# A change to a kernel

A Trainium2 kernel in Tile for eight cores. Each change is traced through the code before it is run; then its result is given, and at the end why.

## The inputs

From the reference program:

~~~python
kernel_name = 'mk_prb_d1_jaxref_r4_6cadab'
~~~

The reference program's inputs, by name, type and shape, before any split over the cores:

~~~text
L0_attn_x: bfloat16 [4, 1024, 512]
L0_attn_Wq_down: bfloat16 [512, 192]
L0_attn_q_norm_w: bfloat16 [192]
L0_attn_Wq_up: bfloat16 [192, 2048]
L0_attn_Wq_pe: bfloat16 [192, 1024]
L0_attn_Wkv_down: bfloat16 [512, 128]
L0_attn_kv_norm_w: bfloat16 [128]
L0_attn_Wkv_up: bfloat16 [128, 2048]
L0_attn_Wk_pe: bfloat16 [512, 64]
L0_attn_k_pe_norm_w: bfloat16 [64]
L0_attn_Wo: bfloat16 [2048, 512]
L0_ffn_weight: bfloat16 [512, 512]
L0_ffn_rram_variation: bfloat16 [512, 512]
~~~

## The kernel

This version passes the check below. Lines that stand in the diff are not repeated here, as marked.

~~~python
import ml_dtypes
# ... lines 2 to 112 stand in the diff
            else:
                nc.scalar.activation(o, i, AF.Copy, scale=scale)
        def dve_copy(o, i, scale=None):
            if scale is None:
                nc.vector.tensor_copy(o, i)
            else:
                nc.vector.tensor_scalar(o, i, scale, None, ALU.mult)
        cnt = [0]
# ... lines 121 to 302 stand in the diff
            else:
                P = pdg[dgc[0] % NDG]
# ... lines 305 to 319 stand in the diff
            for e in range(2):
                pv4 = po[e][:, 0:258].rearrange("p (b c) -> p b c", c=129)
                r = r_all[:, j, 4 * g + 2 * e:4 * g + 2 * e + 2]
                nc.vector.reciprocal(r, pv4[:, :, 128])
                nc.vector.tensor_tensor(on[:, 2 * e:2 * e + 2, :], pv4[:, :, 0:128], r.unsqueeze(2).to_broadcast([128, 2, 128]), ALU.mult)
            return on
        def otrans(on):
            pt = psG.tile([128, 4, 128], BF16, name="pt", tag="g")
            for hh in range(4):
                nc.tensor.transpose(pt[:, hh, :], on[:, hh, :], ident[:])
            oT = ap_.tile([128, 4, 128], BF16, name="oT", tag="oT", bufs=4)
            ev(oT[:], pt[:])
# ... lines 332 to 360 stand in the diff
        pend = []
# ... lines 362 to 384 stand in the diff
                jj, gg, onn = pend.pop(0)
                oT = otrans(onn)
                if gg == 0:
                    pms[jj] = psG.tile([128, 512], F32, name="pm", tag="g")
                oproj(jj, gg, oT, pms[jj])
                if gg == 3:
                    finish(jj, pms.pop(jj))
~~~

## The check

Each version is built for the chip and then run in the instruction-level simulator with its race detector on. The run must end, and the outputs must be finite and agree with the reference within bounds. A version can fail by a data race, a semaphore race, a deadlock, NaN or inf, wrong values, a read of memory that it has not written, or a refusal by the build. The simulator fills memory that was never written with NaN and refuses most reads of bytes that still belong to an earlier tile. Tile gives a tile its slot at its first write; tiles of one tag take their slots in the order in which the code first writes them, while other ready work may be reordered; a deadlock over slots is found when the kernel is built.

## Change 1, to the kernel above

~~~diff
--- before.py
+++ after.py
@@ -2,111 +2,133 @@
 import numpy as np
 import concourse.bass as bass
 from concourse import mybir
+from concourse.libnrt import PhysicalAddress, get_dma_mask_from_physical, logical_to_physical_core_id
 F32 = mybir.dt.float32
 BF16 = mybir.dt.bfloat16
 AF = mybir.ActivationFunctionType
 ALU = mybir.AluOpType
+POOL = mybir.EngineType.Pool
 T = 1024
 D = 512
 H = 16
 SCALE = (128 + 64) ** (-0.5)
 def input_shard_spec():
-    return {"L0_attn_x": (("core_a", "core_b"), None, None)}
+    all8 = ("core_a", "core_b", "hbm")
+    return {
+        "L0_attn_x": (("core_a", "core_b"), None, None),
+        "L0_attn_Wq_up": (None, all8),
+        "L0_attn_Wo": (all8, None),
+        "L0_ffn_weight": (all8, None),
+        "L0_ffn_rram_variation": (all8, None),
+    }
 def _tables():
     inv = (1.0 / np.float32(10000.0) ** (np.arange(0, 64, 2, dtype=np.float32) / np.float32(64))).astype(np.float32)
     pos = np.arange(T, dtype=np.float32)
     fr = np.outer(pos, inv).astype(np.float32)
     emb = np.concatenate([fr, fr], axis=-1)
     cos, sin = np.cos(emb).astype(np.float32), np.sin(emb).astype(np.float32)
-    cosn = cos.reshape(8, 128, 64).transpose(1, 0, 2)
     sgn = np.concatenate([-np.ones(32), np.ones(32)]).astype(np.float32)
-    sinn = (sin * sgn).reshape(8, 128, 64).transpose(1, 0, 2)
-    nat = np.concatenate([cosn.reshape(128, 512), sinn.reshape(128, 512)], axis=1).astype(np.float32)
+    nat = np.zeros((2, 128, 2, 4, 64), np.float32)
     csq = np.zeros((2, 128, 512), np.float32)
-    mask = np.zeros((2, 128, 64), np.float32)
+    mask = np.zeros((2, 128, 2, 64), np.float32)
     for h in range(2):
         p = np.array([256 * j + 128 * b + 64 * h + r for j in range(4) for b in range(2) for r in range(64)])
         csq[h, :64] = cos[p].T
         csq[h, 64:] = sin[p].T
-        mask[h] = (np.arange(128)[:, None] <= np.arange(64)[None, :] + 64 * h).astype(np.float32)
-    return nat.astype(ml_dtypes.bfloat16), csq, mask.astype(ml_dtypes.bfloat16), np.eye(128).astype(ml_dtypes.bfloat16)
+        nat[h, :, 0] = cos[p].reshape(4, 128, 64).transpose(1, 0, 2)
+        nat[h, :, 1] = (sin * sgn)[p].reshape(4, 128, 64).transpose(1, 0, 2)
+        tri = (np.arange(64)[:, None] <= np.arange(64)[None, :]).astype(np.float32)
+        for b in range(2):
+            mask[h, 64 * b:64 * b + 64, b] = tri
+            mask[h, 64 * (1 - b):64 * (1 - b) + 64, b] = float(h)
+    bf = ml_dtypes.bfloat16
+    return nat.reshape(2, 128, 512), csq, mask.reshape(2, 128, 128).astype(bf), np.eye(128).astype(bf)
+def route(arm, rank):
+    lg = arm.logical - arm.logical % 8 + rank
+    phys = logical_to_physical_core_id(lg, arm.node_id_4, trn_type="TRN2")
+    pa = PhysicalAddress.from_phys(phys)
+    return pa, get_dma_mask_from_physical(int(arm) % 128, phys)
+def engines(mask, first, n):
+    es = [e for e in range(16) if mask >> e & 1]
+    return sum(1 << e for e in es[first:first + n])
 def kernel(tc, ins, outs):
+    from contextlib import ExitStack
     nc = tc.nc
-    x = ins["L0_attn_x"]
     out = outs[0]
     nat_np, csq_np, mask_np, id_np = _tables()
-    nat_d = nc.inline_tensor(nat_np, name="rope_nat")
+    nat_d = nc.inline_tensor(nat_np, name="rope_keys")
     csq_d = nc.inline_tensor(csq_np, name="rope_own")
     mask_d = nc.inline_tensor(mask_np, name="cmask")
     id_d = nc.inline_tensor(id_np, name="ident")
-    half = nc.sync.partition_id() % 2
     nc.scalar.preload_act_table_set("natural_log_exp_and_others")
-    from contextlib import ExitStack
     with ExitStack() as es:
         cp = es.enter_context(tc.sbuf_pool(name="const", bufs=1))
         ep = es.enter_context(tc.sbuf_pool(name="early", bufs=1))
         ap_ = es.enter_context(tc.sbuf_pool(name="attn", bufs=1))
         psS = es.enter_context(tc.psum_pool(name="psS", bufs=2))
         psG = es.enter_context(tc.psum_pool(name="psG", bufs=4))
-        xnat = ep.tile([128, 8, 512], BF16, name="xnat")
+        recv = cp.tile([128, 4, 256], BF16, name="recv")
+        wqaG = cp.tile([128, 8, 512], BF16, name="wqaG")
+        woG = cp.tile([128, 8, 1280], BF16, name="woG")
+        every = [cp.tile([128, 8, 512], BF16, name=f"every{j}") for j in range(4)]
+        for j, e in enumerate(every):
+            (nc.gpsimd if j == 3 else nc.vector).memset(e[:], 0.0)
+        cc = es.enter_context(tc.collective(
+            replica_groups=[list(range(8))],
+            shared_outs=[recv[:], wqaG[:], woG[:]] + [e[:] for e in every], sems=7))
+        body(nc, tc, cc, ins, out, cp, ep, ap_, psS, psG, recv, wqaG, woG, every, nat_d, csq_d, mask_d, id_d)
+def body(nc, tc, cc, ins, out, cp, ep, ap_, psS, psG, recv, wqaG, woG, every, nat_d, csq_d, mask_d, id_d):
+        s_kv, s_wqa, s_wo, *s_out = cc.sems
+        x = ins["L0_attn_x"]
+        pid = nc.sync.partition_id()
+        half = pid % 2
         xown = cp.tile([128, 4, 512], BF16, name="xown")
         wd = ep.tile([128, 4, 384], BF16, name="wd")
-        wkv = ep.tile([128, 2048], BF16, name="wkv")
-        wqup = ep.tile([128, 2, 2048], BF16, name="wqup", tag="bigw", bufs=2)
+        wkv = ep.tile([128, 2, 128], BF16, name="wkv")
+        wqup = ep.tile([128, 2, 256], BF16, name="wqup")
+        wo = ep.tile([128, 2, 512], BF16, name="wo")
+        fw = ep.tile([64, 512], BF16, name="fw")
+        fr = ep.tile([64, 512], BF16, name="fr")
         wper = ep.tile([128, 2, 16, 64], BF16, name="wper")
         wpe = cp.tile([128, 2, 16, 2, 64], BF16, name="wpe")
         ident = cp.tile([128, 128], BF16, name="ident")
-        maskt = cp.tile([128, 64], BF16, name="maskt")
+        maskt = cp.tile([128, 2, 64], BF16, name="maskt")
         csq = cp.tile([128, 512], F32, name="csq")
-        nat = ep.tile([128, 2, 8, 64], BF16, name="nat")
+        nat = ep.tile([128, 2, 4, 64], F32, name="nat")
         qnw = cp.tile([128, 2], BF16, name="qnw")
         kvw = cp.tile([128, 1], BF16, name="kvw")
         kpw = cp.tile([128, 64], BF16, name="kpw")
         qnwf = cp.tile([128, 2], F32, name="qnwf")
         kvwf = cp.tile([128, 1], F32, name="kvwf")
-        xb = x[0].rearrange("(i p) d -> p i d", p=128)
-        xo = x[0].rearrange("(j b h r) d -> b h r j d", b=2, h=2, r=64)
-        nc.gpsimd.memset(wqup[64:128, 1, :], 0.0)
+        eps = cp.tile([128, 2], F32, name="eps")
+        nc.gpsimd.memset(eps[:, 0:1], 1e-5)
+        nc.gpsimd.memset(eps[:, 1:2], 1e-6)
+        nc.vector.memset(wqup[64:128, 1, :], 0.0)
         nc.gpsimd.memset(wper[64:128, 1, :, :], 0.0)
         nc.gpsimd.memset(qnw[:], 0.0)
+        xo = x[0].rearrange("(j b h r) d -> b h r j d", b=2, h=2, r=64)
         nc.scalar.dma_start(ident[:], id_d[:, :])
-        for q in range(4):
-            nc.sync.dma_start(xnat[:, 2 * q:2 * q + 2, :], xb[:, 2 * q:2 * q + 2, :])
-            if q == 0:
-                nc.scalar.dma_start(wd[:, :, 0:128], ins["L0_attn_Wkv_down"].rearrange("(k p) n -> p k n", p=128))
-                nc.scalar.dma_start(wd[:, :, 128:192], ins["L0_attn_Wk_pe"].rearrange("(k p) n -> p k n", p=128))
-        for b2 in range(2):
-            nc.sync.dma_start(xown[64 * b2:64 * b2 + 64, :, :], xo[b2, bass.ds(half, 1)].squeeze(0))
+        nc.scalar.dma_start(wqup[:, 0, :], ins["L0_attn_Wq_up"][0:128, :])
+        nc.scalar.dma_start(wqup[0:64, 1, :], ins["L0_attn_Wq_up"][128:192, :])
+        nc.sync.dma_start(wkv[:], ins["L0_attn_Wkv_up"].rearrange("c (a r d) -> r c a d", a=2, r=8)[bass.ds(pid, 1)].squeeze(0))
+        for q in range(2):
+            for b2 in range(2):
+                nc.sync.dma_start(xown[64 * b2:64 * b2 + 64, 2 * q:2 * q + 2, :], xo[b2, bass.ds(half, 1), :, 2 * q:2 * q + 2].squeeze(0))
+        nc.scalar.dma_start(wd[:, :, 0:128], ins["L0_attn_Wkv_down"].rearrange("(k p) n -> p k n", p=128))
+        nc.scalar.dma_start(wd[:, :, 128:192], ins["L0_attn_Wk_pe"].rearrange("(k p) n -> p k n", p=128))
+        nc.scalar.dma_start(wd[:, :, 192:384], ins["L0_attn_Wq_down"].rearrange("(k p) n -> p k n", p=128))
         nc.gpsimd.dma_start(kpw[:], ins["L0_attn_k_pe_norm_w"][:].unsqueeze(0).to_broadcast([128, 64]))
-        nc.sync.dma_start(wkv[:], ins["L0_attn_Wkv_up"][:, :])
-        nc.scalar.dma_start(wd[:, :, 192:384], ins["L0_attn_Wq_down"].rearrange("(k p) n -> p k n", p=128))
         nc.gpsimd.dma_start(kvw[:], ins["L0_attn_kv_norm_w"][:].unsqueeze(1))
         nc.gpsimd.dma_start(qnw[:, 0:1], ins["L0_attn_q_norm_w"][0:128].unsqueeze(1))
         nc.gpsimd.dma_start(qnw[0:64, 1:2], ins["L0_attn_q_norm_w"][128:192].unsqueeze(1))
-        nc.sync.dma_start(nat[:], nat_d[:, :].rearrange("p (a i d) -> p a i d", a=2, d=64))
-        nc.sync.dma_start(wqup[:, 0, :], ins["L0_attn_Wq_up"][0:128, :])
-        nc.sync.dma_start(wqup[0:64, 1, :], ins["L0_attn_Wq_up"][128:192, :])
+        nc.sync.dma_start(nat[:], nat_d[bass.ds(half, 1)].squeeze(0).rearrange("p (a i d) -> p a i d", a=2, d=64))
+        nc.sync.dma_start(wo[:], ins["L0_attn_Wo"].rearrange("(h p) n -> p h n", p=128))
+        nc.sync.dma_start(fw[:], ins["L0_ffn_weight"][:, :])
+        nc.sync.dma_start(fr[:], ins["L0_ffn_rram_variation"][:, :])
         nc.sync.dma_start(wper[:, 0], ins["L0_attn_Wq_pe"][0:128, :].rearrange("p (h d) -> p h d", d=64))
         nc.sync.dma_start(wper[0:64, 1], ins["L0_attn_Wq_pe"][128:192, :].rearrange("p (h d) -> p h d", d=64))
         nc.sync.dma_start(csq[:], csq_d[bass.ds(half, 1)].squeeze(0))
-        nc.sync.dma_start(maskt[:], mask_d[bass.ds(half, 1)].squeeze(0))
-        for dd in range(2):
-            nc.gpsimd.tensor_copy(wpe[:, :, :, dd, :], wper[:])
-        wo_r = ins["L0_attn_Wo"].rearrange("(h p) n -> p h n", p=128)
-        wos = []
-        for hf in range(2):
-            w = ep.tile([128, 8, 512], BF16, name="wo", tag="bigw", bufs=2)
-            nc.sync.dma_start(w[:], wo_r[:, 8 * hf:8 * hf + 8, :])
-            wos.append(w)
-        fw = ep.tile([128, 4, 512], BF16, name="fw")
-        fr = ep.tile([128, 4, 512], BF16, name="fr")
-        nc.sync.dma_start(fw[:], ins["L0_ffn_weight"].rearrange("(k p) n -> p k n", p=128))
-        nc.sync.dma_start(fr[:], ins["L0_ffn_rram_variation"].rearrange("(k p) n -> p k n", p=128))
-        nc.vector.tensor_copy(qnwf[:], qnw[:])
-        nc.vector.tensor_copy(kvwf[:], kvw[:])
-        eps = cp.tile([128, 2], F32, name="eps")
-        nc.gpsimd.memset(eps[:, 0:1], 1e-5)
-        nc.gpsimd.memset(eps[:, 1:2], 1e-6)
+        nc.sync.dma_start(maskt[:], mask_d[bass.ds(half, 1)].squeeze(0).rearrange("p (a d) -> p a d", a=2))
         def act_copy(o, i, scale=None):
             if scale is None:
                 nc.scalar.copy(o, i)
@@ -121,182 +143,177 @@
         def ev(o, i, scale=None):
             cnt[0] += 1
             (act_copy if cnt[0] % 2 else dve_copy)(o, i, scale)
-        ckvT = cp.tile([128, 1024], BF16, name="ckvT")
-        kpeT = cp.tile([128, 1024], BF16, name="kpeT")
+        wkT = ep.tile([128, 2, 128], BF16, name="wkT")
+        wqT = ep.tile([128, 4, 128], BF16, name="wqT")
+        pt = psG.tile([128, 4, 128], BF16, name="pt", tag="g")
+        for i in range(2):
+            nc.tensor.transpose(pt[:, i, :], wkv[:, i, :], ident[:])
+        act_copy(wkT[:], pt[:, 0:2, :])
+        pt = psG.tile([128, 4, 128], BF16, name="pt", tag="g")
+        for c in range(2):
+            for i in range(2):
+                nc.tensor.transpose(pt[:, 2 * c + i, :], wqup[:, c, 128 * i:128 * i + 128], ident[:])
+        dve_copy(wqT[:], pt[:])
+        pw = psG.tile([128, 512], F32, name="pw", tag="g")
+        for i in range(4):
+            nc.tensor.matmul(pw[:, 128 * i:128 * i + 128], wqT[:, i, :], wkT[:, 0, :], start=(i == 0), stop=(i == 3))
+        wqaS = ep.tile([128, 512], BF16, name="wqaS")
+        act_copy(wqaS[:], pw[:])
+        cc.remote_dma_broadcast_einops(wqaG[:], wqaS[:], remote_sem=s_wqa, repeat="R p f -> S p R f")
+        cc.wait_inc(s_wqa, 16, acquire=[wqaG[:]])
+        ckvT = cp.tile([128, 4, 2, 128], BF16, name="ckvT")
+        kpeT = cp.tile([128, 4, 2, 128], BF16, name="kpeT")
         cqT = cp.tile([128, 2, 512], BF16, name="cqT")
-        ckv1 = cp.tile([128, 8, 130], BF16, name="ckv1")
-        kn = ep.tile([128, 8, 64], F32, name="kn")
-        nc.gpsimd.memset(ckv1[:, :, 128:130], 1.0)
-        mv = ep.tile([128, 12, 2], F32, name="mv")
-        rst = ep.tile([128, 12], F32, name="rst")
-        ss = ep.tile([128, 24], F32, name="ss")
-        nc.gpsimd.memset(ss[:], 1.0)
-        rs2 = ep.tile([128, 24], F32, name="rs2")
+        ckv1 = cp.tile([128, 4, 2, 130], BF16, name="ckv1")
+        kn = ep.tile([128, 4, 64], F32, name="kn")
+        stg = ep.tile([128, 4, 256], BF16, name="stg")
+        nc.gpsimd.memset(ckv1[:, :, :, 128:130], 1.0)
+        mv = ep.tile([128, 4, 2], F32, name="mv")
+        lt = ep.tile([128, 4], F32, name="lt")
+        rst = ep.tile([128, 4], F32, name="rst")
+        ss = ep.tile([128, 4, 3], F32, name="ss")
+        lt2 = ep.tile([128, 4, 3], F32, name="lt2")
+        rs2 = ep.tile([128, 4, 3], F32, name="rs2")
         cqn = ep.tile([128, 4, 256], BF16, name="cqn")
-        nc.gpsimd.memset(cqn[:], 0.0)
-        def ln_pair(src, t0, tag):
-            for t in (0, 1):
+        nc.gpsimd.memset(cqn[:, :, 192:256], 0.0)
+        t1 = ep.tile([128, 4, 64], F32, name="t1")
+        t2 = ep.tile([128, 4, 64], F32, name="t2")
+        kr = stg[:, :, 128:256]
+        pds = []
+        for q in range(2):
+            js = slice(2 * q, 2 * q + 2)
+            for j in (2 * q, 2 * q + 1):
                 st = ep.tile([128, 6], F32, name="st", tag="st", bufs=4)
-                nc.vector.bn_stats(st[:], src[:, t, :])
-                nc.vector.bn_aggr(mv[:, t0 + t, :], st[:])
-            lt = ep.tile([128, 2], F32, name="lt", tag="lt", bufs=4)
-            nc.scalar.activation(lt[:], mv[:, t0:t0 + 2, 1], AF.Ln, bias=eps[:, 0:1])
-            nc.scalar.activation(rst[:, t0:t0 + 2], lt[:], AF.Exp, scale=-0.5)
-        def xt_tile(src, t0):
-            xn = ep.tile([128, 512], BF16, name="xn", tag="xn", bufs=3)
-            nc.vector.tensor_scalar(xn[:], src, mv[:, t0, 0:1], rst[:, t0:t0 + 1], ALU.subtract, ALU.mult)
-            pt = psG.tile([128, 4, 128], BF16, name="pt", tag="g")
-            for k in range(4):
-                nc.tensor.transpose(pt[:, k, :], xn[:, 128 * k:128 * k + 128], ident[:])
-            xT = ep.tile([128, 4, 128], BF16, name="xT", tag="xT", bufs=3)
-            ev(xT[:], pt[:])
-            return xT
-        def rstd(dst, src, n):
-            lt = ep.tile([128, 8], F32, name="lt2", tag="lt2", bufs=4)
-            w = src.shape[-1]
-            nc.scalar.activation(lt[:, 0:w], src, AF.Ln, bias=eps[:, 1:2], scale=1.0 / n)
-            nc.scalar.activation(dst, lt[:, 0:w], AF.Exp, scale=-0.5)
-        sq = ep.tile([128, 192], BF16, name="sqj", tag="sqj", bufs=2)
-        for q in range(4):
-            ln_pair(xnat[:, 2 * q:2 * q + 2, :], 2 * q, "n")
-            pss = []
-            for t in range(2):
-                i = 2 * q + t
-                xT = xt_tile(xnat[:, i, :], i)
-                pd = psS.tile([128, 1024], F32, name="ps", tag="ps")
+                nc.vector.bn_stats(st[:], xown[:, j, :])
+                nc.vector.bn_aggr(mv[:, j, :], st[:])
+            nc.scalar.activation(lt[:, js], mv[:, js, 1], AF.Ln, bias=eps[:, 0:1])
+            nc.scalar.activation(rst[:, js], lt[:, js], AF.Exp, scale=-0.5)
+            for j in (2 * q, 2 * q + 1):
+                xn = ep.tile([128, 512], BF16, name="xn", tag="xn", bufs=4)
+                nc.vector.tensor_scalar(xn[:], xown[:, j, :], mv[:, j, 0:1], rst[:, j:j + 1], ALU.subtract, ALU.mult)
+                pt = psS.tile([128, 4, 128], BF16, name="pt", tag="ps")
                 for k in range(4):
-                    nc.tensor.matmul(pd[:, 0:192], xT[:, k, :], wd[:, k, 0:192], start=(k == 0), stop=(k == 3))
-                sq = ep.tile([128, 192], BF16, name="sqj", tag="sqj", bufs=2)
-                nc.scalar.activation(sq[:, 0:128], pd[:, 0:128], AF.Square, accum_out=ss[:, i:i + 1])
-                nc.scalar.activation(sq[:, 128:192], pd[:, 128:192], AF.Square, accum_out=ss[:, 8 + i:9 + i])
-                rstd(rs2[:, i:i + 1], ss[:, i:i + 1], 128)
-                rstd(rs2[:, 8 + i:9 + i], ss[:, 8 + i:9 + i], 64)
-                nc.vector.tensor_scalar(ckv1[:, i, 0:128], pd[:, 0:128], rs2[:, i:i + 1], None, ALU.mult)
-                nc.vector.scalar_tensor_tensor(kn[:, i, :], pd[:, 128:192], rs2[:, 8 + i:9 + i], kpw[:], ALU.mult, ALU.mult)
-        for q in range(2):
-            ln_pair(xown[:, 2 * q:2 * q + 2, :], 8 + 2 * q, "o")
-            for t in range(2):
-                j = 2 * q + t
-                xT = xt_tile(xown[:, j, :], 8 + j)
-                pd = psS.tile([128, 1024], F32, name="ps", tag="ps")
+                    nc.tensor.transpose(pt[:, k, :], xn[:, 128 * k:128 * k + 128], ident[:])
+                xT = ep.tile([128, 4, 128], BF16, name="xT", tag="xT", bufs=4)
+                ev(xT[:], pt[:])
+                pd = psG.tile([128, 512], F32, name="pd", tag="g")
                 for k in range(4):
-                    nc.tensor.matmul(pd[:, 0:192], xT[:, k, :], wd[:, k, 192:384], start=(k == 0), stop=(k == 3))
-                sq = ep.tile([128, 192], BF16, name="sqj", tag="sqj", bufs=2)
-                nc.scalar.activation(sq[:], pd[:, 0:192], AF.Square, accum_out=ss[:, 16 + j:17 + j])
-                rstd(rs2[:, 16 + j:17 + j], ss[:, 16 + j:17 + j], 192)
-                nc.vector.tensor_scalar(cqn[:, j, 0:192], pd[:, 0:192], rs2[:, 16 + j:17 + j], None, ALU.mult)
+                    nc.tensor.matmul(pd[:, 0:384], xT[:, k, :], wd[:, k, :], start=(k == 0), stop=(k == 3))
+                for s, (a, b) in enumerate(((0, 128), (128, 192), (192, 384))):
+                    sq = ep.tile([128, 192], BF16, name="sqj", tag="sqj", bufs=2)
+                    nc.scalar.activation(sq[:, 0:b - a], pd[:, a:b], AF.Square, scale=float((b - a) ** -0.5), accum_out=ss[:, j, s:s + 1])
+                pds.append(pd)
+            nc.scalar.activation(lt2[:, js], ss[:, js], AF.Ln, bias=eps[:, 1:2])
+            nc.scalar.activation(rs2[:, js], lt2[:, js], AF.Exp, scale=-0.5)
+            for j in (2 * q, 2 * q + 1):
+                pd = pds[j]
+                nc.vector.tensor_scalar(stg[:, j, 0:128], pd[:, 0:128], rs2[:, j, 0:1], None, ALU.mult)
+                nc.vector.scalar_tensor_tensor(kn[:, j, :], pd[:, 128:192], rs2[:, j, 1:2], kpw[:], ALU.mult, ALU.mult)
+                nc.vector.tensor_scalar(cqn[:, j, 0:192], pd[:, 192:384], rs2[:, j, 2:3], None, ALU.mult)
+        nc.vector.tensor_tensor(t1[:], kn[:], nat[:, 0], ALU.mult)
+        nc.gpsimd.tensor_tensor(t2[:, :, 0:32], kn[:, :, 32:64], nat[:, 1, :, 0:32], ALU.mult)
+        nc.gpsimd.tensor_tensor(t2[:, :, 32:64], kn[:, :, 0:32], nat[:, 1, :, 32:64], ALU.mult)
+        nc.vector.tensor_tensor(kr[:, :, 0:64], t1[:], t2[:], ALU.add)
+        nc.vector.tensor_copy(kr[:, :, 64:96], kr[:, :, 32:64])
+        nc.vector.tensor_scalar(kr[:, :, 96:128], kr[:, :, 0:32], -1.0, None, ALU.mult)
+        for arm in tc.SwitchCoreId([POOL], n=256):
+            pa, msk = route(arm, arm.logical % 8 ^ 1)
+            cc.remote_dma_fused([
+                bass.RemoteDMATransfer(
+                    dma_engine_mask=engines(msk, 8 * b2, 8),
+                    srcs=[stg[64 * b2:64 * b2 + 64]],
+                    dsts=[bass.Dst(recv[64 * (1 - b2):64 * (1 - b2) + 64], rid=pa.rid, pnc=pa.pnc, write_sem=s_kv.sem)],
+                    alu_op=bass.HOSTGEN_ALU_COPY)
+                for b2 in range(2)])
+        cc.wait_inc(s_kv, 16, acquire=[recv[:]])
+        nc.vector.tensor_copy(qnwf[:], qnw[:])
+        nc.vector.tensor_copy(kvwf[:], kvw[:])
         for c in range(2):
-            pt = psG.tile([128, 4, 128], BF16, name="pt", tag="g")
+            pt = psS.tile([128, 4, 128], BF16, name="pt", tag="ps")
             for j in range(4):
                 nc.tensor.transpose(pt[:, j, :], cqn[:, j, 128 * c:128 * c + 128], ident[:])
             ev(cqT[:, c, :], pt[:].rearrange("p a b -> p (a b)"), qnwf[:, c:c + 1])
-        kr = ep.tile([128, 8, 2, 64], BF16, name="kr")
-        t1 = ep.tile([128, 8, 64], F32, name="fa", tag="fa", bufs=2)
-        t2 = ep.tile([128, 8, 64], F32, name="fb", tag="fb", bufs=2)
-        nc.gpsimd.tensor_tensor(t1[:], kn[:], nat[:, 0], ALU.mult)
-        nc.gpsimd.tensor_tensor(t2[:, :, 0:32], kn[:, :, 32:64], nat[:, 1, :, 0:32], ALU.mult)
-        nc.gpsimd.tensor_tensor(t2[:, :, 32:64], kn[:, :, 0:32], nat[:, 1, :, 32:64], ALU.mult)
-        nc.vector.tensor_tensor(kr[:, :, 0, :], t1[:], t2[:], ALU.add)
-        nc.vector.tensor_copy(kr[:, :, 1, 0:32], kr[:, :, 0, 32:64])
-        nc.vector.tensor_scalar(kr[:, :, 1, 32:64], kr[:, :, 0, 0:32], -1.0, None, ALU.mult)
-        for a in range(2):
-            pt = psG.tile([128, 4, 128], BF16, name="pt", tag="g")
-            for i in range(4):
-                nc.tensor.transpose(pt[:, i, :], ckv1[:, 4 * a + i, 0:128], ident[:])
-            ev(ckvT[:, 512 * a:512 * a + 512], pt[:].rearrange("p a b -> p (a b)"), kvwf[:, 0:1])
-        for a in range(2):
-            pt = psG.tile([128, 4, 128], BF16, name="pt", tag="g")
-            for i in range(4):
-                nc.tensor.transpose(pt[:, i, :], kr[:, 4 * a + i].rearrange("p a b -> p (a b)"), ident[:])
-            ev(kpeT[:, 512 * a:512 * a + 512], pt[:].rearrange("p a b -> p (a b)"))
-        wkT = ep.tile([128, 16, 128], BF16, name="wkT")
-        for a in range(4):
-            pt = psG.tile([128, 4, 128], BF16, name="pt", tag="g")
-            for i in range(4):
-                nc.tensor.transpose(pt[:, i, :], wkv[:, (4 * a + i) * 128:(4 * a + i + 1) * 128], ident[:])
-            ev(wkT[:, 4 * a:4 * a + 4, :], pt[:])
-        wqa = cp.tile([128, 2, 16, 128], BF16, name="wqa")
-        def wqa_group(g):
-            wqT = ep.tile([128, 2, 4, 128], BF16, name="wqT", tag="wqT", bufs=2)
-            for c in range(2):
-                pt = psG.tile([128, 4, 128], BF16, name="pt", tag="g")
-                for i in range(4):
-                    h = 4 * g + i
-                    nc.tensor.transpose(pt[:, i, :], wqup[:, c, h * 128:(h + 1) * 128], ident[:])
-                ev(wqT[:, c], pt[:])
-            pw = psS.tile([128, 1024], F32, name="ps", tag="ps")
-            for c in range(2):
-                for i in range(4):
-                    h = 4 * g + i
-                    nc.tensor.matmul(pw[:, c * 512 + i * 128:c * 512 + i * 128 + 128], wqT[:, c, i, :], wkT[:, h // 2, :],
-                                     start=(i == 0), stop=(i == 3))
-            ev(wqa[:, :, 4 * g:4 * g + 4, :], pw[:].rearrange("p (c a b) -> p c a b", c=2, b=128))
-        wvo = cp.tile([128, 16, 512], BF16, name="wvo")
-        def wvo_group(g):
-            for i in range(0, 4, 2):
-                h = 4 * g + i
-                pw = psS.tile([128, 1024], F32, name="ps", tag="ps")
-                for e in range(2):
-                    nc.tensor.matmul(pw[:, 512 * e:512 * e + 512], wkT[:, 8 + h // 2, :], wos[h // 8][:, h % 8 + e, :], start=True, stop=True)
-                ev(wvo[:, h:h + 2, :].rearrange("p a b -> p (a b)"), pw[:], kvwf[:, 0:1])
+        for dd in range(2):
+            nc.vector.tensor_copy(wpe[:, :, :, dd, :], wper[:])
+        def key_side(src, b0):
+            for b2 in range(2):
+                p = 64 * (b2 ^ b0)
+                nc.vector.tensor_copy(ckv1[p:p + 64, :, b2, 0:128], src[p:p + 64, :, 0:128])
+            for dst, lo, sc in ((ckvT, 0, kvwf[:, 0:1]), (kpeT, 128, None)):
+                pt = psS.tile([128, 4, 2, 64], BF16, name="pt", tag="ps")
+                for j in range(4):
+                    nc.tensor.transpose(pt[:, j].rearrange("p a b -> p (a b)"), src[:, j, lo:lo + 128], ident[:])
+                for b2 in range(2):
+                    p = 64 * (b2 ^ b0)
+                    ev(dst[:, :, b2, p:p + 64], pt[:, :, b2 ^ b0, :], sc)
+        key_side(stg, 0)
+        woS = ep.tile([128, 1280], BF16, name="woS")
+        wr = ep.tile([128, 512], BF16, name="wr")
+        nc.gpsimd.memset(wr[64:128, :], 0.0)
+        pw = psS.tile([128, 1024], F32, name="ps", tag="ps")
+        for e in range(2):
+            nc.tensor.matmul(pw[:, 512 * e:512 * e + 512], wkT[:, 1, :], wo[:, e, :], start=True, stop=True)
+        ev(woS[:, 0:1024], pw[:], kvwf[:, 0:1])
+        fa = ep.tile([64, 512], F32, name="fa")
+        fb = ep.tile([64, 512], F32, name="fb")
+        nc.vector.tensor_scalar(fa[:], fw[:], 0.2, 0.6, ALU.is_gt, ALU.mult)
+        nc.vector.tensor_scalar(fb[:], fw[:], -0.2, -0.6, ALU.is_lt, ALU.mult)
+        nc.gpsimd.tensor_tensor(fa[:], fa[:], fb[:], ALU.add)
+        nc.gpsimd.tensor_tensor(wr[0:64, :], fa[:], fr[:], ALU.add)
+        pt = psG.tile([128, 4, 128], BF16, name="pt", tag="g")
+        for c in range(4):
+            nc.tensor.transpose(pt[:, c, :], wr[:, 128 * c:128 * c + 128], ident[:])
+        ev(woS[:, 1024:1280].rearrange("p (a b) -> p a b", b=64), pt[:, :, 0:64])
+        cc.remote_dma_broadcast_einops(woG[:], woS[:], remote_sem=s_wo, repeat="R p f -> S p R f")
+        cc.wait_inc(s_wo, 16, acquire=[woG[:]])
+        key_side(recv, 1)
         qa = cp.tile([128, 16, 512], BF16, name="qa")
         qp = cp.tile([128, 16, 512], BF16, name="qp")
         def qproj(h):
             pq = psS.tile([128, 1024], F32, name="ps", tag="ps")
             for c in range(2):
-                nc.tensor.matmul(pq[:, 0:512], wqa[:, c, h, :], cqT[:, c, :], start=(c == 0), stop=(c == 1))
+                nc.tensor.matmul(pq[:, 0:512], wqaG[:, h // 2, 256 * c + 128 * (h % 2):256 * c + 128 * (h % 2) + 128], cqT[:, c, :], start=(c == 0), stop=(c == 1))
             for c in range(2):
                 nc.tensor.matmul(pq[:, 512:1024], wpe[:, c, h].rearrange("p a b -> p (a b)"), cqT[:, c, :],
                                  start=(c == 0), stop=(c == 1))
             nc.scalar.copy(qa[:, h, :], pq[:, 0:512])
             nc.vector.tensor_tensor(qp[:, h, :], pq[:, 512:1024], csq[:], ALU.mult)
         xqT = cp.tile([128, 4, 512], BF16, name="xqT")
-        fwT = cp.tile([128, 4, 512], BF16, name="fwT")
-        wr = fr
-        xq = ep.tile([128, 4, 512], BF16, name="xq", tag="xnat")
-        def ffn_pool():
-            for j in range(4):
-                t = ep.tile([128, 512], F32, name="fa", tag="fa", bufs=2)
-                b = ep.tile([128, 512], F32, name="fb", tag="fb", bufs=2)
-                nc.gpsimd.tensor_scalar(t[:], xown[:, j, :], mv[:, 8 + j, 0:1], rst[:, 8 + j:9 + j], ALU.subtract, ALU.mult)
-                nc.gpsimd.tensor_scalar(b[:], t[:], -0.33, -0.5, ALU.is_lt, ALU.mult)
-                nc.gpsimd.tensor_scalar(t[:], t[:], 0.33, 0.5, ALU.is_gt, ALU.mult)
-                nc.gpsimd.tensor_tensor(xq[:, j, :], t[:], b[:], ALU.add)
-            for k in range(4):
-                a = ep.tile([128, 512], F32, name="fa", tag="fa", bufs=2)
-                b = ep.tile([128, 512], F32, name="fb", tag="fb", bufs=2)
-                nc.gpsimd.tensor_scalar(a[:], fw[:, k, :], 0.2, 0.6, ALU.is_gt, ALU.mult)
-                nc.gpsimd.tensor_scalar(b[:], fw[:, k, :], -0.2, -0.6, ALU.is_lt, ALU.mult)
-                nc.gpsimd.tensor_tensor(a[:], a[:], b[:], ALU.add)
-                nc.gpsimd.tensor_tensor(wr[:, k, :], a[:], fr[:, k, :], ALU.add)
-        def ffn_tr(k, isw):
+        thr = ep.tile([128, 2, 4], F32, name="thr")
+        std = ep.tile([128, 4], F32, name="std")
+        def ffn_x():
+            nc.scalar.activation(std[:], lt[:], AF.Exp, scale=0.5)
+            nc.vector.scalar_tensor_tensor(thr[:, 0], std[:], 0.33, mv[:, :, 0], ALU.mult, ALU.add)
+            nc.vector.scalar_tensor_tensor(thr[:, 1], std[:], -0.33, mv[:, :, 0], ALU.mult, ALU.add)
+        def ffn_tr(j):
+            lo = ep.tile([128, 512], BF16, name="xlo", tag="xlo", bufs=2)
+            xq = ep.tile([128, 512], BF16, name="xq", tag="xq", bufs=2)
+            nc.vector.tensor_scalar(lo[:], xown[:, j, :], thr[:, 1, j:j + 1], None, ALU.is_lt)
+            nc.vector.scalar_tensor_tensor(xq[:], xown[:, j, :], thr[:, 0, j:j + 1], lo[:], ALU.is_gt, ALU.subtract)
             pt = psG.tile([128, 4, 128], BF16, name="pt", tag="g")
-            src, dst = (wr, fwT) if isw else (xq, xqT)
             for c in range(4):
-                nc.tensor.transpose(pt[:, c, :], src[:, k, 128 * c:128 * c + 128], ident[:])
-            ev(dst[:, :, 128 * k:128 * k + 128], pt[:])
+                nc.tensor.transpose(pt[:, c, :], xq[:, 128 * c:128 * c + 128], ident[:])
+            ev(xqT[:, :, 128 * j:128 * j + 128], pt[:], 0.5)
         NDG = 3
         pdg = [cp.tile([128, 2, 4, 128], BF16, name=f"pdg{i}") for i in range(NDG)]
         for t in pdg:
             nc.gpsimd.memset(t[:, 1, :, 0:64], 0.0)
         dgc = [0]
         r_all = cp.tile([128, 4, 16], F32, name="r_all")
-        every = {}
         def scores(j, g, c):
             ps = psS.tile([128, 1024], F32, name="ps", tag="ps")
             qs = qa[:, 4 * g:4 * g + 4, 128 * j:128 * j + 128]
             qs2 = qp[:, 4 * g:4 * g + 4, 128 * j:128 * j + 128]
             last = c == j
             for s in range(2):
-                kt = 2 * c + s
                 if last and s == 1:
                     o = ps[:, 512:768]
                     a, b = qs[:, :, 64:128], qs2[:, :, 64:128]
                 else:
                     o = ps[:, 512 * s:512 * s + 512]
                     a, b = qs, qs2
-                nc.tensor.matmul(o, ckvT[:, 128 * kt:128 * kt + 128], a, start=True, stop=False)
-                nc.tensor.matmul(o, kpeT[:, 128 * kt:128 * kt + 128], b, start=False, stop=True)
+                nc.tensor.matmul(o, ckvT[:, c, s, :], a, start=True, stop=False)
+                nc.tensor.matmul(o, kpeT[:, c, s, :], b, start=False, stop=True)
             if not last:
                 P = ap_.tile([128, 2, 4, 128], BF16, name="P", tag="P", bufs=4)
                 nc.scalar.activation(P[:].rearrange("p a b c -> p (a b c)"), ps[:], AF.Exp, scale=SCALE)
@@ -305,15 +322,15 @@
                 dgc[0] += 1
                 nc.scalar.activation(P[:, 0].rearrange("p b c -> p (b c)"), ps[:, 0:512], AF.Exp, scale=SCALE)
                 nc.scalar.activation(P[:, 1, :, 64:128], ps[:, 512:768].rearrange("p (b c) -> p b c", c=64), AF.Exp, scale=SCALE)
-                m = maskt[:].unsqueeze(1).to_broadcast([128, 4, 64])
-                nc.vector.tensor_tensor(P[:, 0, :, 0:64], P[:, 0, :, 0:64], m, ALU.mult)
-                nc.vector.tensor_tensor(P[:, 1, :, 64:128], P[:, 1, :, 64:128], m, ALU.mult)
+                for s in range(2):
+                    m = maskt[:, s].unsqueeze(1).to_broadcast([128, 4, 64])
+                    nc.vector.tensor_tensor(P[:, s, :, 64 * s:64 * s + 64], P[:, s, :, 64 * s:64 * s + 64], m, ALU.mult)
             return P
         def pv(j, g, c, P, po):
             for s in range(2):
                 kt = 2 * c + s
                 for hh in range(4):
-                    nc.tensor.matmul(po[hh // 2][:, (hh % 2) * 129:(hh % 2) * 129 + 129], P[:, s, hh, :], ckv1[:, kt, 0:129],
+                    nc.tensor.matmul(po[hh // 2][:, (hh % 2) * 129:(hh % 2) * 129 + 129], P[:, s, hh, :], ckv1[:, c, s, 0:129],
                                      start=(kt == 0 and hh % 2 == 0), stop=(kt == 2 * j + 1 and hh % 2 == 1))
         def norm(j, g, po):
             on = ap_.tile([128, 4, 128], BF16, name="on", tag="on", bufs=3)
@@ -332,29 +349,31 @@
             return oT
         def oproj(j, g, oT, pm):
             for hh in range(4):
-                nc.tensor.matmul(pm[:], oT[:, hh, :], wvo[:, 4 * g + hh, :], start=(g == 0 and hh == 0), stop=False)
+                nc.tensor.matmul(pm[:], oT[:, hh, :], woG[:, (4 * g + hh) // 2, 512 * (hh % 2):512 * (hh % 2) + 512], start=(g == 0 and hh == 0), stop=False)
         def finish(j, pm):
             for k in range(4):
-                nc.tensor.matmul(pm[:], xqT[:, k, 128 * j:128 * j + 128], fwT[:, k, :], start=False, stop=(k == 3))
+                nc.tensor.matmul(pm[:], xqT[:, k, 128 * j:128 * j + 128], woG[:, :, 1024 + 64 * k:1088 + 64 * k], start=False, stop=(k == 3))
             res = ap_.tile([128, 512], BF16, name="res", tag="res", bufs=2)
             nc.vector.tensor_tensor(res[:], pm[:], xown[:, j, :], ALU.add)
-            ev_t = ap_.tile([128, 8, 512], BF16, name="every", tag="every", bufs=2)
-            with tc.collective(replica_groups=[list(range(8))], shared_outs=[ev_t[:]], sems=1) as cc:
-                (recv,) = cc.sems
-                cc.remote_dma_broadcast_einops(ev_t[:], res[:], remote_sem=recv, repeat="R p f -> S p R f")
-                cc.wait_inc(recv, 16, acquire=[ev_t[:]])
+            ev_t = every[j]
+            for arm in tc.SwitchCoreId([POOL], n=256):
+                rank = arm.logical % 8
+                pa, msk = route(arm, 0)
+                cc.remote_dma(ev_t[:, rank, :], res[:], remote_sem=s_out[j], pid=pa.pnc, routing_id=pa.rid,
+                              dma_engine_mask=engines(msk, 0, 8))
+                if rank == 0:
+                    cc.wait_inc(s_out[j], 64, acquire=[ev_t[:]])
             orr = out.rearrange("b (j b2 h r) d -> j b2 h r b d", b2=2, h=2, r=64)
             e4 = ev_t[:].rearrange("p (b h) d -> p b h d", h=2)
             for b2 in range(2):
                 for h in range(2):
                     eng = nc.sync if h else nc.gpsimd
                     eng.dma_start(orr[j, b2, h], e4[64 * b2:64 * b2 + 64, :, h, :])
-        ffn_pool()
-        wqa_group(0)
-        for h in range(4):
-            qproj(h)
+        ffn_x()
         units = [(j, g) for j in (3, 2, 1, 0) for g in range(4)]
         chunks = [(j, g, c) for (j, g) in units for c in range(j + 1)]
+        for h in range(8):
+            qproj(h)
         Ps = {}
         pos = {}
         pms = {}
@@ -362,23 +381,15 @@
         Ps[chunks[0]] = scores(*chunks[0])
         for n, ch in enumerate(chunks):
             j, g, c = ch
-            if j == 3 and g < 3:
-                if c == 0:
-                    wqa_group(g + 1)
-                else:
-                    for h in ((0, 1), (2,), (3,))[c - 1]:
-                        qproj(4 * (g + 1) + h)
+            if j == 3 and g < 2:
+                qproj(8 + 4 * g + c)
             if n + 1 < len(chunks):
                 Ps[chunks[n + 1]] = scores(*chunks[n + 1])
             if c == 0:
                 pos[(j, g)] = [psG.tile([128, 512], F32, name="po", tag="g") for _ in range(2)]
             pv(j, g, c, Ps.pop(ch), pos[(j, g)])
-            if j == 3 and c == 2:
-                wvo_group(g)
-            if j == 3 and g == 3:
-                ffn_tr(c, True)
             if j == 3 and g == 2:
-                ffn_tr(c, False)
+                ffn_tr(c)
             if c == j:
                 pend.append((j, g, norm(j, g, pos.pop((j, g)))))
             while pend and ((c >= 1 or j == 0) and pend[0][:2] != (j, g) or n == len(chunks) - 1):
~~~

### Trace

1. The diff in order.
   - Tables: `nat` becomes per-half F32, and `mask` gains an index b.
   - Sharding: `Wq_up` and `Wo` are cut to two heads per core, and the ffn arrays to 64 rows.
   - Helpers `route` and `engines` are new. One outer collective has seven semaphores over `recv`, `wqaG`, `woG` and `every[0..3]`.
   - Loads shrink, and `wkv` is indexed by `pid`.
   - The weight product goes to `wqaS` and is broadcast.
   - Own tokens only are projected into `stg`, which is exchanged with rank^1.
   - `key_side` fills `ckv1`, `ckvT` and `kpeT`; `woS` is broadcast.
   - The ffn thresholds are rewritten. `scores`, `pv`, `oproj` and `finish` are re-indexed.
   - `finish` sends `res` to rank 0 only. `qproj` is spread differently.

2. Weight product. `wkv` comes from `"c (a r d) -> r c a d"` at `pid`, so a=0 is the key head and a=1 the value head. Core r holds query heads 2r and 2r+1, and both use head r, as the old `h // 2` did. `pt[:, 2 * c + i, :]` holds [d, cin], and `pw` block 2c+i is [cin, ckv]. The reader takes `wqaG[:, h // 2, 256 * c + 128 * (h % 2)...]`: for h=5, c=1 this is core 2, column 384, block 3. The layouts agree. `wqup[64:128, 1, :]` is zeroed before use. The four matmuls share one bank with the start flag only on i=0; the PSUM page of the Trainium skill says later disjoint columns find their bits clear and overwrite, which fits.

3. Norms. `Square` with `scale=(b-a)**-0.5` and a row sum gives the mean square, then Ln with 1e-6 and Exp with -0.5. Was the removed `memset(ss)` needed? For q=0, j=0 and 1 write all three columns s before `ss[:, js]` is read, so no unwritten byte is read. `lt[:, js]` is likewise filled for both q before `ffn_x` reads all of `lt`.

4. Key exchange. `stg` partition 64b+r holds token 256j+128b+64h+r. The send puts `stg[64*b2...]` at `recv[64*(1-b2)...]`. `key_side(stg, 0)` writes partitions 64·b2 of `ckv1[..., b2, :]`, and `key_side(recv, 1)` writes 64·(b2^1), where the partner's b=b2 lies. In the transposes, column block `b2 ^ b0` goes to columns p of the same value. For b2=0, b0=1: p=64, block 1, dst columns 64:128. Both halves of every tile are written, and `ckv1[:, :, :, 128:130]` holds ones.

5. Mask. Own keys for s=b sit at partitions 64b with `tri`; the partner's sit at 64(1-b) with `float(h)`. With h=1 the partner is earlier and allowed; with h=0 it is later and barred. Multiplication covers query columns 64s to 64s+64. For s=0 the b=1 queries see all 128 keys, which is causal. For s=1 the b=0 columns of `pdg` are still zeroed.

6. Semaphore counts. `s_kv`: two transfers of eight engines each give 16, if the mask has sixteen bits; `engines(msk, 8, 8)` would be empty otherwise. The body of `get_dma_mask_from_physical` is not printed. `s_wqa` and `s_wo` use the same broadcast and count of 16 over eight cores as the removed block. `s_out[j]`: eight ranks times eight engines is 64, the value waited for. Seven semaphores unpack as three plus four, one per stream, so no wait can be met by another stream's increments.

7. Could a remote write land before a core's memset of `every`? The memsets stand before `tc.collective(... shared_outs=...)`, so they precede entry. Whether the plain `remote_dma` honours the readiness signal lies in the unseen builder. The order of sends and waits is the same on all cores, each send before its own wait in the code, so no cross-core cycle shows.

8. Weights to output. `woS[:, 0:1024]` has e at 512e, and `oproj` reads `512 * (hh % 2)` at core `(4g+hh)//2`; g=2, hh=3 is head 11, core 5, second half. The ffn piece is [128, 4, 64] at 1024+64k. `finish` reads `[:, :, 1024+64k:1088+64k]`, giving 8·64 = 512 columns in row order. `wr[64:128]` is zeroed, so the transpose reads no unwritten bytes.

9. Ffn activations. x > mean+0.33·std minus x < mean-0.33·std gives ±1 or 0, and `ev(..., 0.5)` halves it. `std` is Exp(0.5·Ln(var+eps)). This matches the old test apart from rounding at the threshold. `lo` and `xown` both start at partition 0.

10. Order and slots. `qproj` covers heads 0–7 before the loop, then 8..11 in g=0 and 12..15 in g=1. Scores for (3,2,0) are issued at (3,1,3), after head 11. `xqT` is complete at (3,2,3), and `finish(3)` comes at (2,0,1). PSUM: two 4 KiB plus four 2 KiB slots fill 16 KiB. The worst live `g` set is one `pm`, two `po` and one `pt`; `ffn_tr` and `otrans` each free their `pt` by `ev`. In the projection loop two `pd` wait per q while `pt` uses the other pool, so four slots suffice.

11. Space. The const pool holds near 128 KiB (`every` 32, `qa` and `qp` 32, `woG` 20), early near 45 and attn near 17. That is about 190 KiB against 208, so it fits. No GpSimd operand lies in PSUM.

12. Output. Only `rank == 0` waits on `s_out[j]`, and only core 0's `every[j]` receives `res`. Core 0 writes `e4[..., h, :]` with rank = 2·batch+h, as before. Do the other cores read unwritten bytes? The memset to 0.0 closes that, but they store zeros in their own `out`. If the check compares every core's copy, values are wrong there; the printed text does not say which copy it reads. The zeroing shows that the result is meant to be taken from core 0.

13. Weighing. Layouts, counts, masks and slots all close. The remaining risks are the copy the check reads, then the unseen mask width. The riskiest new access is the peers' write into core 0's `every[j]`, closed by `cc.wait_inc(s_out[j], 64, acquire=[ev_t[:]])`. The forecast is a pass, with wrong values on the other cores as the main alternative.

Verdict before the run: it passes the check (chance of passing: 69 in 100).

### Result

The version passed the check.

## Why change 1 passed

A near version failed with a data race:

~~~text
concourse.bass_interp.WorkerRaceCondition: Worker process crashed during simulation: 1 (exit code 1)
Worker 1 raised bass_rust.RaceCondition: Multi-core race on every3_116: prior op issued by core 0, current op issued by core 0 (detected on core 0)
WRITE(every3_116) without proper synchronization with prior op WRITE(every3_116) which is core 0 Pool instruction #27, but this WRITE is only synchronized with core 0 Pool instructions through #25.
Prior Instruction I-670 :  PL Memset out=[dt.bfloat16@every3_116_set:[[4096, 128], [1, 4096]]] mode=Const constant=0  update:S[Pool_88]++1 layer=timed_kernel
[cut]
~~~

From that version to this one:

~~~diff
--- before.py
+++ after.py
@@ -72,4 +72,6 @@
         woG = cp.tile([128, 8, 1280], BF16, name="woG")
         every = [cp.tile([128, 8, 512], BF16, name=f"every{j}") for j in range(4)]
+        for j, e in enumerate(every):
+            (nc.gpsimd if j == 3 else nc.vector).memset(e[:], 0.0)
         cc = es.enter_context(tc.collective(
             replica_groups=[list(range(8))],
@@ -369,6 +371,4 @@
                     eng.dma_start(orr[j, b2, h], e4[64 * b2:64 * b2 + 64, :, h, :])
         ffn_x()
-        for e in every:
-            nc.gpsimd.memset(e[:], 0.0)
         units = [(j, g) for j in (3, 2, 1, 0) for g in range(4)]
         chunks = [(j, g, c) for (j, g) in units for c in range(j + 1)]
~~~

The easiest place to break is the first write into `every[3]`. Units run with j = 3 first, so `finish(3, ...)` is the first `finish` to send: every core's `cc.remote_dma(ev_t[:, rank, :], res[:], ...)` aims at core 0's tile, core 0's own slice included. The zero fill of that tile must be finished by then. What keeps it right is `(nc.gpsimd if j == 3 else nc.vector).memset(e[:], 0.0)` standing before `tc.collective(... shared_outs=...)` names `every`.

The near version filled the tiles with `nc.gpsimd.memset` after `ffn_x()`, with the collective already open. Its message names the Pool memset I-670 on `every3` as the prior write. It says that a later write by core 0 is synchronized with Pool only through #25, while the memset is #27. That later write is likely core 0's own send; its line is cut.

The deciding rule comes from the message and the moved lines: a local fill of a shared destination after the collective opens need not be ordered before the send into it. That collective entry carries the ordering is likely, not printed. `cc.wait_inc(s_out[j], 64, acquire=[ev_t[:]])` does not help, since it orders this core's later accesses to the tile, not the fill before it. Without any fill the seven other cores would read unwritten bytes (not run).

On a chip. No chip run of this version is shown, and a pass in the simulator leaves that open.

The trace in hindsight. The forecast was right. Step 7 decided it by placing the memsets before the collective, but left open whether `remote_dma` respects entry; the pass shows that in the simulator the fill is ordered before the sends, not that entry is what orders it.
Step 7 is false in "The order of sends and waits is the same on all cores": `if rank == 0:` puts the `s_out[j]` wait in one arm of eight.
Step 6 is false in "would be empty otherwise": a mask of 9 to 15 bits leaves `engines(msk, 8, 8)` one to seven engines.
Step 13 credits `wait_inc` with closing the peers' write; it orders the reads after that write, while the fill before it rests on the memset's place.
Steps 6 and 7 rested on unprinted helper or builder code. The pass also settles the doubt of step 12 about which copy is compared.

To carry over. When a kernel zero-fills a buffer that peers later write through a collective, check that the fill stands before the collective that lists the buffer in `shared_outs`, and do not count a later `wait_inc` as ordering the fill.
